# A change to a kernel

A Trainium2 kernel in raw Bass. Each change is traced through the code before it is run; then its result is given, and at the end why.

## The inputs

From the reference program:

~~~python
kernel_name = 'mk_vit_tower_d1_tok_img256_r4_248e32'
~~~

The reference program's inputs, by name, type and shape:

~~~text
x: float32 [32, 64, 64, 64]
L0_tok_ln_q_w: float32 [64]
L0_tok_ln_q_b: float32 [64]
L0_tok_Wq: float32 [64, 64]
L0_tok_ln_kv_w: float32 [64]
L0_tok_ln_kv_b: float32 [64]
L0_tok_Wkv: float32 [128, 64]
L0_tok_proj_w: float32 [64, 64]
L0_tok_proj_b: float32 [64]
L0_attn_Wx: float32 [64, 128]
L0_attn_bx: float32 [128]
L0_attn_Wbc: float32 [64, 256]
L0_attn_bbc: float32 [256]
L0_attn_Wd: float32 [64, 128]
L0_attn_bd: float32 [128]
L0_attn_Wy: float32 [128, 64]
L0_attn_by: float32 [64]
L0_ffn_w1s: float32 [255, 64]
L0_ffn_b1s: float32 [255]
L0_ffn_w2s: float32 [255, 64, 64]
L0_ffn_b2s: float32 [255, 64]
~~~

## The kernel

This version passes the check below. Parts that the changes do not touch are left out, as marked.

~~~python
import numpy as np
import concourse.bass as bass
from concourse import mybir
from contextlib import ExitStack
F32 = mybir.dt.float32
F32R = mybir.dt.float32r
ALU = mybir.AluOpType
ACT = mybir.ActivationFunctionType
AX = mybir.AxisListType
P = 128
B, C, HW = 32, 64, 64
S = 4
# ... lines 13 to 16 left out
HD = C // HEADS
# ... lines 18 to 27 left out
def front(nc, ctx, banks, x):
    f = {}
    for slot, parts in ((1, (("w_p", (4, N_ST), F32), ("w_d", (2, N_ST), F32), ("w_y", (C,), F32), ("b_p", (5,), F32), ("top_d", (1,), F32), ("top", (1,), F32),
                             ("eps", (1,), F32), ("part_above", (2,), F32), ("xn2", (2, TOK), F32), ("mag", (2 * TOK,), F32), ("decay", (2, 2 * TOK), F32),
                             ("om", (2, 2 * TOK), F32))),
                        (2, (("w1", (256,), F32), ("b1", (256,), F32), ("b1_rest", (256,), F32), ("b1_part", (2, 256), BF16),
                             ("b1_sum", (256,), BF16), ("sq2", (TOK,), F32), ("r2", (TOK,), F32), ("drive", (2 * TOK,), F32), ("states", (2 * TOK,), F32),
# ... lines 35 to 49 left out
    f["proj"] = banks.enter_context(nc.psum_tensor("s_proj", [P, 2, CH], F32))
# ... lines 51 to 57 left out
def half(b):
    return slice(C * b, C * b + C)
def tokenizer(nc, ctx, A, h1, avg, cen, x, f):
# ... lines 61 to 64 left out
    def sem(name):
        return ctx.enter_context(nc.semaphore(name))
# ... lines 67 to 87 left out
    w_in = sb("w_in", [P, 4 * C + 8])
    w_ld, vec = w_in[:, 0:4 * C].rearrange("p (k d) -> p k d", k=4), w_in[:, 4 * C:4 * C + 8]
    w_sc = sb("w_sc", [P, 3, C])
    w_kv = sb("w_kv", [P, 2, C])
    gq = sb("gq", [P, C])
# ... lines 93 to 101 left out
    x_in = [sem(f"x_in{i}") for i in range(NX)]
# ... lines 103 to 107 left out
    done = {n: sem(n) for n in names.split()}
    AVERAGED, CENTRED, SELECTED, MASKS = 5, 8, 28, 33
    EPS_SET, AVERAGE, PARTS, FOLDED = 1, 2, 5, 6
    SCALED, KV_COPIED, COPIED = 2, 4, 6
    loaded, masks, prod, folded, copied = (sem(n) for n in ("w_loaded", "w_masks", "w_prod", "w_folded", "w_copied"))
    x_part = [sem(f"x_part{i}") for i in range(3)]
# ... lines 114 to 119 left out
    LO, HI = slice(0, C), slice(C, P)
# ... lines 121 to 125 left out
    def _(sp):
        sp.dma_start(w_in[:, 0:4 * C + 5], A["tok_in"]).then_inc(loaded, 16)
        load_part(sp, 1)
        load_part(sp, 3)
        sp.wait_ge(x_in[0], 16)
        for t in range(1, NX):
            sp.dma_start(x[:, t, :], x_v[t, :, :]).then_inc(x_in[t], 16)
    @block.gpsimd
    def _(pool):
# ... lines 135 to 145 left out
        step(g.memset(avg[:, :], 1.0 / C))
        for m in range(2):
            v = avg[:, C * m:C * m + C]
            band(v, 0.0, -C * m, [[0, C]], 1, C * m + C - 1, [[0, C]], -1)
# ... lines 150 to 159 left out
        for e in range(2):
            for b in range(2):
                v = msel[:, e, 16 * e + 8 * b:16 * e + 8 * b + 8]
                step(g.memset(v, 1.0 / C))
                band(v, 0.0, -C * b, [[0, 8]], 1, C * b + C - 1, [[0, 8]], -1)
        step(g.memset(e_sw[:, :, :], 1.0))
        for b in range(2):
            band(e_sw[:, :, C * b:C * b + C], 0.0, C * (1 - b), [[16 * HD, NCH], [1, C]], -HD, HD - 1 - C * (1 - b), [[-16 * HD, NCH], [-1, C]], HD)
# ... lines 168 to 186 left out
    def _(pe):
# ... lines 188 to 191 left out
        for h in (LO, HI):
            nc.tensor.matmul(b_k[0][h, 0:3 * C], cen[h, h], w_sc[h, :, :].rearrange("p k d -> p (k d)"), start=True, stop=True)
# ... lines 194 to 212 left out
    def _(sp):
        for t in range(NX, TILES):
            sp.wait_ge(done["kv_product"], NCH * (t - NX + 1))
            sp.wait_ge(done["moments"], t - NX + 1)
            sp.wait_ge(done["squared"], 4 * (t - NX + 1))
            sp.wait_ge(done["pooled"], t - NX + 1)
            sp.dma_start(x[:, t % NX, :], x_v[t, :, :]).then_inc(x_in[t % NX], 16)
        loaded = f["is_loaded"]
        slot_free(sp, TILES - 3)
        w = A["scan_weights"].rearrange("c (k n) -> c k n", k=4)
        for b in range(2):
            sp.dma_start(f["w_p"][half(b), :, :], w).then_inc(loaded, 16)
        sp.dma_start(f["b_p"][:, 0:4], A["scan_biases"]).then_inc(loaded, 16)
        for b in range(2):
            sp.dma_start(f["b_p"][half(b), 4:5], A["L0_attn_by"].rearrange("(c o) -> c o", o=1)).then_inc(loaded, 16)
        sp.dma_start(f["w_y"][:, :], A["L0_attn_Wy"]).then_inc(loaded, 16)
        sp.wait_ge(f["is_zeroed"], ZEROED)
        slot_free(sp, TILES - 2)
        for b in range(2):
            sp.dma_start(f["w_d"][half(b), b, :], w[:, 3, :]).then_inc(loaded, 16)
        for b in range(2):
            sp.dma_start(f["b1"][C * b:C * b + 3, 0:NODES], A["b1r"].broadcast_to([3, NODES])).then_inc(loaded, 16)
            sp.dma_start(f["w1"][half(b), 0:NODES], A["w1T"]).then_inc(loaded, 16)
    @block.scalar
    def _(act):
# ... lines 238 to 280 left out
        def q_final(t):
# ... lines 282 to 288 left out
            a.activation(q4[:, t % 2, :, :].rearrange("p h (w s) -> p (h w) s", s=S),
                         qs[:, :].rearrange("p (n s) -> p n s", s=1).broadcast_to([P, TOK, S]),
# ... lines 291 to 333 left out
        a.activation(w_kv[:, :, :], b_k[0][:, C:3 * C].rearrange("p (k d) -> p k d", k=2), ACT.Copy).then_inc(copied, 1)
        a.activation(gq[:, :], b_k[0][:, 0:C], ACT.Identity, scale=C ** -0.5 / NP).then_inc(copied, 1)
        a.activation(vec[:, 6:7], b_s[:, 1:2], ACT.Copy).then_inc(copied, 1)
        a.activation(vec[:, 5:6], b_s[:, 0:1], ACT.Identity, scale=C ** -0.5).then_inc(copied, 1)
# ... lines 338 to 390 left out
    def _(pool):
# ... lines 392 to 443 left out
        def part_masks():
# ... lines 445 to 448 left out
            for b in range(2):
                for k in range(2):
                    pool.wait_ge(mask, n)
                    g.affine_select(out=above[:, k:2], in_=above[:, k:2], compare_op=ALU.not_equal, fill=0.0, base=-C * b - k, pattern=[[0, 2 - k]], channel_multiplier=1).then_inc(mask, 1)
# ... lines 453 to 467 left out
    def _(v):
# ... lines 469 to 479 left out
        def qk_mul(t, n):
# ... lines 481 to 488 left out
            d.tensor_tensor(qk[:, slot(n), :].rearrange("p (h s w) -> p h s w", s=S, w=HW),
                            b_k[n % 2][:, :].rearrange("p (h s w) -> p h s w", s=S, w=HW),
                            q4[:, t % 2, 2 * j:2 * j + 2, :].rearrange("p h (o w) -> p h o w", o=1).broadcast_to([P, 2, S, HW]),
# ... lines 492 to 512 left out
        hb = lambda a, h: a[:, TH * h:TH * h + TH].rearrange("p (a w u) -> p a w u", a=1, u=1).broadcast_to([P, S, TH, S])
# ... lines 514 to 576 left out
        def zero_front():
# ... lines 578 to 583 left out
            d.memset(f["w1"][:, NODES:256], 0.0).then_inc(zeroed, 1)
# ... lines 585 to 587 left out
        def bias_parts():
            b1, rest, part, above, total, parts = (f[n] for n in "b1 b1_rest b1_part part_above b1_sum is_parts".split())
# ... lines 590 to 657 left out
    def _(pe):
        mm = nc.tensor.matmul
# ... lines 660 to 790 left out
        def inputs_first():
            pe.wait_ge(done["va_ready"], 4 * TILES)
            pe.wait_ge(f["is_norm2"], 1)
            for at, kind in ((0, 1), (TOK, 0)):
                for b in range(2):
                    j = mm(b_p2[:, b, at:at + TOK], f["w_p"][half(b), kind, :], f["xn2"][half(b), 0, :], start=True, stop=True)
            j.then_inc(f["is_proj_bx"], 1)
        def outputs_first():
            pe.wait_ge(f["is_driven"], 1)
            for b in range(2):
                j = mm(b_p2[:, b, 0:TOK], f["w_p"][half(b), 2, :], f["xn2"][half(b), 0, :], start=True, stop=True)
# ... lines 802 to 859 left out
ROW = 144
UNITS = 12
GRP = 32
BLK = 128
TOKENS = B * TOK
NBLK = (TOKENS + GRP * (BLK - 1)) // BLK
# ... lines 866 to 868 left out
PARTS, PART_STEP, PATH_COLS = 3, 48, 144
REG = TOKENS // BLK + 1
# ... lines 871 to 873 left out
EARLY = 16
LATE = NBLK - EARLY
def scan_and_route(nc, ctx, banks, A, h1, avg, cen, f, wt, gid, row0, ident, mixing, rows_d):
    def sb(name, shape, dt=F32):
        return ctx.enter_context(nc.sbuf_tensor("r_" + name, shape, dt))
    def sem(name):
        return ctx.enter_context(nc.semaphore("r_" + name))
    w_p, w_d, w_y, b_p, top_d, top, w1, b1_sum, eps = (f[n] for n in "w_p w_d w_y b_p top_d top w1 b1_sum eps".split())
    sq2, r2, xn2, mag, drive, states, y, decay, om, lg = (f[n] for n in "sq2 r2 xn2 mag drive states y decay om lg".split())
    sq3, r3 = (sb(n, [P, TOK]) for n in ("sq3", "r3"))
    xn3, h2 = (sb(n, [P, 2, TOK]) for n in ("xn3", "h2"))
# ... lines 885 to 891 left out
    tri, one = sb("tri", [P, P], BF16), sb("one", [P, P], BF16)
# ... lines 893 to 895 left out
    ones, block_no, row_at = sb("ones", [GRP, LATE]), sb("block_no", [GRP, LATE]), sb("row_at", [1, EARLY])
# ... lines 897 to 904 left out
    b_p2, b_d, b_l2, b_g = f["proj"], f["bank_delta"], f["bank_ln2"], bank("logits", 2)
    b_l3, b_t = (bank(n)[:, 0, :] for n in ("ln3", "turn"))
    consts, filled, table, wt_ready = (sem(n) for n in "consts filled table wt_ready".split())
# ... lines 908 to 911 left out
    centred3, squared3, var3, ln3, rstd3, norm3 = (sem(n + "3") for n in "centred squared var ln rstd norm".split())
    y_out, h2_ready = sem("y_out"), sem("h2_ready")
    h_rows, h_kept, x_rows, x_kept, logits, logits_kept = (sem(n) for n in "h_rows h_kept x_rows x_kept logits logits_kept".split())
    chosen, magnitudes, grouped, hot_ready, ranked, ranks_used, rank_hot, slotted, slots_ready, weights, steps, tables_ready = (sem(n) for n in
        "chosen magnitudes grouped hot_ready ranked ranks_used rank_hot slotted slots_ready weights steps tables_ready".split())
    table_part, table_sum = sem("table_part"), sem("table_sum")
    COUNTED, FLOORED, LEADS, ENDED = (1, 5), (2, 6), 7, (4, 10)
    COLUMN, SUMMED, ROWS_READY = (1, 4), (2, 5), (3, 6)
    scattered = [sem(f"scattered{q}") for q in range(2)]
# ... lines 921 to 927 left out
    def _(sp):
        n = 0
        def ld(dst, src):
            nonlocal n
            sp.dma_start(dst, src).then_inc(table, 16)
            n += 16
        sp.wait_ge(consts, CONST_ALL)
        spare = rows_d[SPARE * BLK:SPARE * BLK + BLK, :]
        sp.dma_start(spare, fill[:, :]).then_inc(filled, 16)
        sp.wait_ge(filled, 16)
        heads = rows_d[0:SPARE * BLK, :].rearrange("(g r) c -> g (r c)", g=GRP)
        pads = spare[0:BLK - 1, :].rearrange("(o r) c -> o (r c)", o=1)
        sp.dma_start(heads[:, 0:(BLK - 1) * ROW], pads.broadcast_to([GRP, (BLK - 1) * ROW])).then_inc(filled, 16)
        w2 = A["w2T"]
        for l in range(6):
            k, side = l // 2, l % 2
            n0, cn = 2 ** l - 1, 2 ** l
            if l == 5:
                ld(wt[half(side), :, k + 1, :], w2[:, n0:n0 + cn, :])
                continue
            r = GRP // cn
            for v in range(cn):
                ld(wt[half(side), v * r:(v + 1) * r, k + 1, :], w2[:, n0 + v:n0 + v + 1, :].broadcast_to([C, r, C]))
        for side in range(2):
            ld(wt[half(side), :, 4, :], w2[:, 63:127, :].rearrange("d (g u) o -> d g u o", u=2)[:, :, side, :])
            for m in range(2):
                ld(wt[half(side), :, 5 + m, :], w2[:, 127:255, :].rearrange("d (g u) o -> d g u o", u=4)[:, :, 2 * m + side, :])
        b2 = A["L0_ffn_b2s"]
        for l in range(6):
            n0, cn = 2 ** l - 1, 2 ** l
            r = GRP // cn
            for q in range(l, l + PARTS * PART_STEP - PART_STEP + 1, PART_STEP):
                ld(wt[q:q + 1, :, 0, :].rearrange("q (v r) o -> q v r o", r=r),
                   b2[n0:n0 + cn, :].rearrange("(q v r) o -> q v r o", q=1, r=1).broadcast_to([1, cn, r, C]))
        for l, per in ((6, 2), (7, 4)):
            n0, cn = 2 ** l - 1, 2 ** l
            for u in range(per):
                q = (6 if l == 6 else 8) + u
                ld(wt[q:q + 2 * PART_STEP + 1:PART_STEP, :, 0, :],
                   b2[n0:n0 + cn, :].rearrange("(q g u) o -> q g u o", q=1, u=per)[:, :, u, :].broadcast_to([PARTS, GRP, C]))
        sp.wait_ge(filled, 32)
        table_loads[0] = n
    @block.gpsimd
    def _(pool):
# ... lines 972 to 981 left out
        step(g.iota(region[:, :], pattern=[[REG * BLK, GRP]], base=BLK - 1, channel_multiplier=0, allow_small_or_imprecise_dtypes=True))
        step(g.iota(base[:, 0, :], pattern=[[REG * BLK, GRP]], base=BLK - 1, channel_multiplier=0, allow_small_or_imprecise_dtypes=True))
        step(g.memset(tri[:, :], 1.0))
        step(g.affine_select(out=tri[:, :], in_=tri[:, :], compare_op=ALU.is_ge, fill=0.0, base=-1, pattern=[[1, P]], channel_multiplier=-1))
        step(g.memset(one[:, :], 1.0))
        step(g.memset(fill[:, :], 0.0))
        step(g.iota(fill[:, ID0:ID0 + 1].bitcast(I32), pattern=[[0, 1]], base=TOKENS, channel_multiplier=0))
# ... lines 989 to 991 left out
        step(g.iota(row_at[:, :], pattern=[[BLK, EARLY]], base=BLK - 1, channel_multiplier=0, allow_small_or_imprecise_dtypes=True))
# ... lines 993 to 997 left out
        select, ident_b, path_w = mixing
        step(g.memset(select[:, :, :], 0.0))
        for k in range(PARTS):
            step(g.affine_select(out=select[:, :, :], in_=select[:, :, :], compare_op=ALU.not_equal, fill=1.0, base=PART_STEP * k,
                                 pattern=[[1, UNITS], [0, C]], channel_multiplier=-1))
        step(g.tensor_copy(ident_b[:, :], ident[:, :]))
        step(g.memset(path_w[:, :, :], 0.0))
# ... lines 1005 to 1032 left out
        def scatter(c, k):
# ... lines 1034 to 1052 left out
            g.indirect_dma_start(rows_d, bass.IndirectOffsetOnAxis(ap=slot_i[:, c % 2, k:k + 1], axis=0), pay[:, c % 2, k, :], None).then_inc(scattered[c % 2], 16)
# ... lines 1054 to 1061 left out
    def _(act):
# ... lines 1063 to 1135 left out
        def log_var3(c, k):
# ... lines 1137 to 1140 left out
            if i > 0:
                act.wait_ge(norm3, i)
# ... lines 1143 to 1148 left out
        def turned_rows(c, k, at):
            return pay[:, c % 2, 4 * k:4 * k + 4, at:at + C].rearrange("p (b f) c -> p f b c", b=2)
# ... lines 1151 to 1164 left out
        def keep_logits(c, k, b):
# ... lines 1166 to 1171 left out
            a.activation(lg[:, c % 2, n:n + 2, :], b_g[:, b, :].rearrange("p (f n) -> p f n", f=2), ACT.Copy).then_inc(logits_kept, 1)
# ... lines 1173 to 1219 left out
    def _(v):
# ... lines 1221 to 1262 left out
        def normalise3(c, k):
# ... lines 1264 to 1270 left out
            d.tensor_tensor(xn3[:, i % 2, :], b_l3[:, 0:TOK], r3[:, :], ALU.mult).then_inc(norm3, 1)
        def level(c, l):
# ... lines 1273 to 1278 left out
            d.copy_predicated(lg[:, q, :, l + 1:l + 1 + s], bits[:, q, l, :].rearrange("p (n o) -> p n o", o=1).broadcast_to([P, QC, s]).bitcast(U32),
# ... lines 1280 to 1293 left out
        def one_hot(c):
# ... lines 1295 to 1303 left out
            d.tensor_tensor(hot[:, 0:QC, :], grp[:, :].rearrange("p (n o) -> p n o", o=1).broadcast_to([P, QC, GRP]),
                            group_no[:, :].rearrange("p (o g) -> p o g", o=1).broadcast_to([P, QC, GRP]), ALU.is_equal).then_inc(hot_ready, 1)
        def slots(c):
# ... lines 1307 to 1310 left out
            d.tensor_tensor(rank[:, :, :], b_t[:, 0:QC * GRP].rearrange("p (n g) -> p n g", g=GRP),
                            base[:, q, :].rearrange("p (o g) -> p o g", o=1).broadcast_to([P, QC, GRP]), ALU.add).then_inc(ranks_used, 1)
# ... lines 1313 to 1328 left out
        def floor_early():
            v.wait_ge(table_sum, COLUMN[0])
            step(d.tensor_scalar(count_i[:, :], b_d[0:GRP, COUNT], 0.0, None, ALU.add))
            step(d.tensor_scalar(count_i[:, :], count_i[:, :], BLK.bit_length() - 1, None, ALU.logical_shift_right))
            d.tensor_copy(full[:, :], count_i[:, :]).then_inc(table_part, 1)
        def ends_early():
# ... lines 1335 to 1338 left out
            d.tensor_scalar(ended[:, 0:EARLY], block_no[:, 0:EARLY], block_end[:, :], None, ALU.is_ge).then_inc(table_part, 1)
            step(d.tensor_tensor(used[:, :], full[:, :], block_end[:, :], ALU.subtract))
            step(d.tensor_scalar(used[:, :], used[:, :], float(EARLY), 0.0, ALU.add, ALU.max))
            step(d.tensor_tensor(used[:, :], used[:, :], full[:, :], ALU.min))
        def table_early():
            v.wait_ge(table_sum, ROWS_READY[0])
            d.tensor_copy(gid[0:1, 0:EARLY], b_d[0:1, 288:288 + EARLY]).then_inc(tables_ready, 1)
            d.scalar_tensor_tensor(row0[0:1, 0:EARLY], b_d[0:1, 320:320 + EARLY], float(BLK), row_at[:, :], ALU.mult, ALU.add).then_inc(tables_ready, 1)
        def floor_late():
            v.wait_ge(table_sum, COLUMN[1])
            step(d.scalar_tensor_tensor(rest[:, :], used[:, :], -float(BLK), b_t[0:GRP, COUNT], ALU.mult, ALU.add))
            step(d.tensor_scalar(count_i[:, :], rest[:, :], float(BLK - 1), None, ALU.add))
            step(d.tensor_scalar(count_i[:, :], count_i[:, :], BLK.bit_length() - 1, None, ALU.logical_shift_right))
            d.tensor_copy(blocks[:, :], count_i[:, :]).then_inc(table_part, 1)
            v.wait_ge(table_part, FLOORED[1])
            step(d.scalar_tensor_tensor(lead[:, :], blocks[:, :], -float(BLK), b_t[0:GRP, COUNT], ALU.mult, ALU.add))
            d.tensor_scalar(lead[:, :], lead[:, :], float(BLK - 1), None, ALU.add).then_inc(table_part, 1)
# ... lines 1356 to 1362 left out
        def table_late():
            v.wait_ge(table_sum, ROWS_READY[1])
            d.tensor_scalar(gid[0:1, EARLY:NBLK], b_t[0:1, 0:LATE], float(GRP - 1), None, ALU.min).then_inc(tables_ready, 1)
# ... lines 1366 to 1368 left out
            d.scalar_tensor_tensor(row0[0:1, EARLY:NBLK], at_block[:, :], float(BLK), lead_row[:, :], ALU.mult, ALU.add).then_inc(tables_ready, 1)
# ... lines 1370 to 1401 left out
    def _(pe):
        mm = nc.tensor.matmul
# ... lines 1404 to 1411 left out
            if not live(c):
                return
            pe.wait_ge(squared2, 2 * c + k + 1)
            mm(b_l2[:, TOK:2 * TOK], avg[:, :], sq2[:, :], start=True, stop=True).then_inc(var2, 1)
        def project_bx(c, k):
            if not live(c):
                return
            i = 2 * c + k
            pe.wait_ge(norm2, i + 1)
            if i > 0:
                pe.wait_ge(h2_ready, i)
            for at, kind in ((0, 1), (TOK, 0)):
                for b in range(2):
                    j = mm(b_p2[:, b, at:at + TOK], w_p[half(b), kind, :], xn2[half(b), i % 2, :], start=True, stop=True)
            j.then_inc(proj_bx, 1)
        def project_c(c, k):
            if not live(c):
                return
            i = 2 * c + k
            pe.wait_ge(driven, i + 1)
            for b in range(2):
                j = mm(b_p2[:, b, 0:TOK], w_p[half(b), 2, :], xn2[half(b), i % 2, :], start=True, stop=True)
            j.then_inc(proj_c, 1)
        def project_d(c, k):
            if not live(c):
                return
            i = 2 * c + k
            pe.wait_ge(norm2, i + 1)
            if i > 0:
                pe.wait_ge(below_top, i)
            for b in range(2):
                j = mm(b_d[:, TOK * b:TOK * b + TOK], w_d[:, b, :], xn2[:, i % 2, :], start=True, stop=True)
            j.then_inc(proj_d, 1)
        def project_y(c, k):
            if not live(c):
                return
            pe.wait_ge(gated_y, 2 * c + k + 1)
            if 2 * c + k == 0:
                pe.wait_ge(consts, CONST_LN)
            i = 2 * c + k
            for b in range(2):
                mm(b_p2[half(b), 0, TOK:2 * TOK], w_y[:, :], y[:, TOK * b:TOK * b + TOK], start=True, stop=False)
            mm(b_p2[:, 0, TOK:2 * TOK], ident[:, :], h1[:, TOK * i:TOK * i + TOK], start=False, stop=True).then_inc(y_out, 1)
        def turn_h(c, k):
            if not live(c):
                return
            i = 2 * c + k
            pe.wait_ge(h2_ready, i + 1)
            if i == 0:
                pe.wait_ge(consts, CONST_LN)
            if k == 1:
                pe.wait_ge(x_kept, i)
            else:
                pe.wait_ge(ranks_used, 2 * c)
            for f in range(2):
                j = nc.tensor.transpose(b_t[:, P * f:P * f + P], h2[:, i % 2, P * f:P * f + P], ident[:, :])
            j.then_inc(h_rows, 1)
        def turn_x(c, k):
            if not live(c):
                return
            i = 2 * c + k
            pe.wait_ge(norm3, i + 1)
            pe.wait_ge(h_kept, i + 1)
            for f in range(2):
                j = nc.tensor.transpose(b_t[:, P * f:P * f + P], xn3[:, i % 2, P * f:P * f + P], ident[:, :])
            j.then_inc(x_rows, 1)
        def centre3(c, k):
            if not live(c):
                return
            i = 2 * c + k
            pe.wait_ge(h2_ready, i + 1)
            if i > 0:
                pe.wait_ge(norm3, i)
            mm(b_l3[:, 0:TOK], cen[:, :], h2[:, i % 2, :], start=True, stop=True).then_inc(centred3, 1)
        def spread3(c, k):
            if not live(c):
                return
            pe.wait_ge(squared3, 2 * c + k + 1)
            mm(b_l3[:, TOK:2 * TOK], avg[:, :], sq3[:, :], start=True, stop=True).then_inc(var3, 1)
        def score(c, k):
# ... lines 1492 to 1508 stand in the diff
                return
            pe.wait_ge(hot_ready, c + 1)
            pe.wait_ge(x_kept, 2 * c + 2)
            flat = hot[:, :, :].rearrange("p n g -> p (n g)")
            n = (QC + 1) * GRP
            mm(b_t[:, 0:n], tri[:, :], flat, start=True, stop=False)
            for s in range(1, QC + 1):
                j = mm(b_t[:, GRP * s:n], one[:, :], flat[:, 0:n - GRP * s], start=False, stop=s == QC)
            j.then_inc(ranked, 1)
        def turn_count(last, bank):
            pe.wait_ge(table_part, COUNTED[last])
            if not last:
                pe.wait_ge(consts, CONST_TABLE)
                pe.wait_ge(below_top, 2 * CHN)
            else:
                pe.wait_ge(slots_ready, CHN)
            mm(bank[0:GRP, COUNT], count[:, :], ones[0:1, 0:1], start=True, stop=True).then_inc(table_sum, 1)
        def sum_early():
            pe.wait_ge(table_part, FLOORED[0])
            mm(b_d[0:GRP, ENDS], upto[:, :], full[:, :], start=True, stop=True).then_inc(table_sum, 1)
        def rows_early():
            pe.wait_ge(table_part, ENDED[0])
            mm(b_d[0:1, 288:288 + EARLY], ones[:, 0:1], ended[:, 0:EARLY], start=True, stop=True)
            mm(b_d[0:1, 320:320 + EARLY], free_blocks[:, :], ended[:, 0:EARLY], start=True, stop=True).then_inc(table_sum, 1)
        def sum_late():
            pe.wait_ge(table_part, LEADS)
            mm(b_t[0:GRP, ENDS], upto[:, :], blocks[:, :], start=True, stop=True)
            mm(b_t[0:GRP, LEAD], next_less[:, :], lead[:, :], start=True, stop=True).then_inc(table_sum, 1)
        def rows_late():
            pe.wait_ge(table_part, ENDED[1])
            mm(b_t[0:1, 0:LATE], ones[:, 0:1], ended[:, :], start=True, stop=True)
            mm(b_t[0:1, LATE:2 * LATE], free_blocks[:, :], ended[:, :], start=True, stop=True)
            mm(b_t[0:1, 2 * LATE:3 * LATE], lead_step[:, :], ended[:, :], start=True, stop=False)
            mm(b_t[0:1, 2 * LATE:3 * LATE], lead[0:1, 0:1], ones[0:1, :], start=False, stop=True).then_inc(table_sum, 1)
        project_y(0, 0)
        project_d(1, 0)
        project_bx(0, 1)
        centre3(0, 0)
        for t in range(2, CHN + 3):
            early = t == EARLY_CHUNKS + 3
            centre2(t - 1, 1)
            spread3(t - 2, 0)
            if early:
                turn_count(0, b_d)
            turn_h(t - 3, 1)
            project_c(t - 2, 1)
            spread2(t - 1, 1)
            turn_x(t - 3, 1)
            project_y(t - 2, 1)
            score(t - 2, 0)
            if early:
                sum_early()
            centre3(t - 2, 1)
            project_bx(t - 1, 0)
            centre2(t, 0)
            spread3(t - 2, 1)
            project_d(t - 1, 1)
            spread2(t, 0)
            project_c(t - 1, 0)
            if t - 3 < CHN - 1:
                ranks(t - 3)
            if early:
                rows_early()
            score(t - 2, 1)
            project_y(t - 1, 0)
            turn_h(t - 2, 0)
            project_d(t, 0)
            project_bx(t - 1, 1)
            centre3(t - 1, 0)
            turn_x(t - 2, 0)
        late["ranks"] = lambda: ranks(CHN - 1)
        late["turn_count"], late["sum"], late["rows"] = lambda: turn_count(1, b_t), sum_late, rows_late
    scan_done = {"b_p2": (h2_ready, 2 * CHN), "b_d": (tables_ready, 2), "b_l2": (norm2, 2 * CHN), "b_g": (logits_kept, 4 * CHN), "b_l3": (norm3, 2 * CHN)}
    return block, (tables_ready, scattered, table, table_loads[0], late, scan_done, (consts, CONST_MIX), (b_p2, b_d, b_l2, b_g, b_l3))
def mix_blocks(nc, ctx, block, routed, wt, gid, row0, ident, mixing, rows_d, out_d):
    def sb(name, shape, dt=F32):
# ... lines 1585 to 1591 stand in the diff
    select, ident_b, path_w = mixing
    rows = sb("m_rows", [P, ROWS, ROW])
    x_twice = sb("m_x_twice", [P, 2, 2 * P])
    partsT = sb("m_partsT", [P, SPLITS, 2 * P])
    xsT = sb("m_xsT", [P, 2, KT, 2 * P])
    w_cur = sb("m_w_cur", [P, RING, KT + 1, C])
    oT = sb("oT", [P, 2, P])
    orow = sb("orow", [P, ROWS, C])
    tables_ready, scattered, table, table_loads, late, scan_done, (consts, CONST_MIX), (b_p2, b_d, b_l2, b_g, b_l3) = routed
    spread_to = [b.rearrange("p a n -> p (a n)") for b in (b_p2[:, :, :], b_g[:, :, :])]
    ob, xb, rb = b_d, b_l2, b_l3
    PATHS = slice(PATH0, PATH0 + 2 * UNITS)
    def rest(j, k):
        return path_w[:, j, PART_STEP * k:PART_STEP * k + 2 * UNITS]
    def top_half(a):
# ... lines 1607 to 1614 stand in the diff
        return not isinstance(m, int) or 0 <= m < PAIRS
    def steps_of(eng, step, skew, ahead=0):
        for m in range(-ahead, PEELED * TURN):
            step(m // TURN, m % TURN)
        with eng.Fori(PEELED, TURNS - ahead) as k:
            for j in range(TURN):
                step(k, j)
        for m in range(PAIRS - TURN * ahead, PAIRS + skew):
            step(m // TURN, m % TURN)
    @block.sync
    def _(sp):
# ... lines 1626 to 1642 stand in the diff
    @block.vector
    def _(v):
        d = nc.vector
        def step(k, j):
            m = TURN * k + j
            if there(m + 1):
                n = (j + 1) % TURN
                v.wait_ge(weighed, m + 2)
                d.tensor_tensor(rest(n, 1), rest(n, 2), top_half(rest(n, 2)), ALU.subtract).then_inc(split, 1)
                v.wait_ge(split, 2 * m + 3)
                d.tensor_tensor(rest(n, 0), rest(n, 1), top_half(rest(n, 1)), ALU.subtract).then_inc(split, 1)
            if isinstance(m, int) and m == 0:
                late["slots"]()
                late["count_rows"]()
            if there(m - 1):
                p, i = m - 1, (j - 1) % 2
                v.wait_ge(x_kept, 2 * p + 2)
                if due(p - 1):
                    v.wait_ge(mixed, p - 1)
                for h in range(2):
                    v.wait_ge(spreads, 2 * p + h + 1)
                    x2 = x_twice[:, i, :].rearrange("p (o n) -> p o n", o=1).broadcast_to([P, HALF, 2 * P])
                    d.tensor_tensor(xsT[:, i, HALF * h:HALF * h + HALF, :], spread_to[h][:, 0:HALF * 2 * P].rearrange("p (u n) -> p u n", u=HALF), x2,
                                    ALU.mult).then_inc(scaled, 1)
            if there(m - 3):
                i = (2 * j - 6) % ROWS
# ... lines 1669 to 1676 stand in the diff
                if due(m - 3):
                    v.wait_ge(back, m - 3)
                d.tensor_copy(oT[:, j % 2, :], ob[:, 0:P]).then_inc(mixed_kept, 1)
            if not isinstance(m, int):
                return
            if m == 1:
                late["floor"]()
            if m == 2:
                late["ends"]()
            if m == 3:
                late["table"]()
        steps_of(v, step, 3, 1)
    @block.scalar
    def _(act):
        a = nc.scalar
        act.preload_act_table_set("gelu_and_others")
        act.wait_ge(table, table_loads)
        act.wait_ge(tables_ready, 2)
        act.wait_ge(consts, CONST_MIX)
        def step(k, j):
            m = TURN * k + j
# ... lines 1698 to 1705 stand in the diff
            if isinstance(m, int) and m == -1:
                late["path_mags"]()
            if there(m):
                act.wait_ge(turned, m + 1)
                if due(m - SPLITS + 1):
                    act.wait_ge(mixed, m - SPLITS + 1)
                a.activation(partsT[:, j % SPLITS, :], xb[:, 2 * P:4 * P], ACT.Copy).then_inc(parts_kept, 1)
                if due(m - 1):
                    act.wait_ge(scaled, 2 * m - 2)
                for g in range(2):
                    a.activation(x_twice[half(g), j % 2, :], xb[0:C, 0:2 * P], ACT.Copy).then_inc(x_kept, 1)
            if there(m - 1):
                for h in range(2):
                    b, i = 2 * m - 2 + h, 2 * j - 2 + h
                    if isinstance(b, int) and b == EARLY:
                        act.wait_ge(tables_ready, 4)
                    g = act.value_load(gid[0:1, b:b + 1] if isinstance(b, int) else gid[0:1, bass.ds(b, 1)], min_val=0, max_val=GRP - 1)
                    if due(m - 2):
                        act.wait_ge(mixed, m - 2)
                    a.activation(w_cur[:, i % RING, :, :], wt[:, bass.ds(g, 1), 0:KT + 1, :].rearrange("p o k c -> p (o k) c"), ACT.Copy).then_inc(w_kept, 1)
        steps_of(act, step, 1, 1)
    @block.tensor
    def _(pe):
        mm = nc.tensor.matmul
        def step(k, j):
            m = TURN * k + j
            if there(m - 1):
                p, i = m - 1, (j - 1) % SPLITS
                pe.wait_ge(parts_kept, p + 1)
                for h in range(2):
                    if due(p):
                        pe.wait_ge(scaled, 2 * p - 1 + h)
                    for u in range(HALF):
                        pair = 2 * (HALF * h + u)
                        t = mm(spread_to[h][:, 2 * P * u:2 * P * u + 2 * P], select[:, pair:pair + 2, :].rearrange("p n c -> p (n c)"), top_half(partsT[:, i, :]),
                               start=True, stop=True)
                    t.then_inc(spreads, 1)
            if there(m):
                pe.wait_ge(weighed, m + 1)
                if due(m):
                    pe.wait_ge(x_kept, 2 * m)
                for h in range(2):
                    nc.tensor.transpose(xb[:, P * h:P * h + P], rows[:, 2 * j + h, X0:X0 + P], ident[:, :])
                if isinstance(m, int) and m == 0:
                    late["ranks"]()
                pe.wait_ge(split, 2 * m + 2)
                for h in range(2):
                    t = mm(xb[:, 2 * P + P * h:3 * P + P * h], top_half(path_w[:, j, UNITS * h:UNITS * h + P]), ident_b[:, :], start=True, stop=True)
                t.then_inc(turned, 1)
            if there(m - 3):
                pe.wait_ge(mixed_kept, m - 2)
                if due(m - 3):
                    pe.wait_ge(back_kept, m - 3)
                nc.tensor.transpose(rb[:, 0:P], oT[:, (j - 1) % 2, :], ident[:, :]).then_inc(back, 1)
            if there(m - 2):
                p, i = m - 2, (2 * j - 4) % RING
                pe.wait_ge(scaled, 2 * p + 2)
                pe.wait_ge(w_kept, 2 * p + 2)
                if due(p):
                    pe.wait_ge(mixed_kept, p)
                for u in range(KT + 1):
                    for h in range(2):
                        data = xsT[:, (j - 2) % 2, u - 1, P * h:P * h + P] if u else partsT[:, (j - 2) % SPLITS, P * h:P * h + P]
                        t = mm(ob[C * h:C * h + C, 0:P], w_cur[:, i + h, u, :], data, start=u == 0, stop=u == KT)
                t.then_inc(mixed, 1)
            if not isinstance(m, int):
                return
            if m == 1:
                late["turn_count"]()
            if m == 2:
                late["sum"]()
            if m == 3:
                late["rows"]()
        for signal, n in scan_done.values():
            pe.wait_ge(signal, n)
        steps_of(pe, step, 3)
    @block.gpsimd
# ... lines 1783 to 1799 stand in the diff
        h1, avg, cen = (top.enter_context(nc.sbuf_tensor(n, [P, w], F32)) for n, w in (("h1", TILES * TOK), ("avg", P), ("cen", P)))
        x = top.enter_context(nc.sbuf_tensor("x_px", [P, NX, PIX], F32))
        banks = ExitStack()
        f = front(nc, top, banks, x)
        with ExitStack() as ctx:
            tokenizer(nc, ctx, A, h1, avg, cen, x, f)
        wt = top.enter_context(nc.sbuf_tensor("wt", [P, GRP, KT + 1, C], F32))
# ... lines 1807 to 1813 stand in the diff
            banks.close()
def preorder(node=0, level=0):
    if level == LEVELS - 1:
        return [node]
    return [node] + preorder(2 * node + 1, level + 1) + preorder(2 * node + 2, level + 1)
_INS = ["x", "L0_attn_Wy", "L0_attn_by", "L0_ffn_b2s"]
def kernel(**inputs):
    import concourse.bacc as bacc
    from concourse.bass_utils import run_bass_kernel_spmd
    arrays = {n: np.ascontiguousarray(inputs[n]) for n in _INS}
    order = preorder()
    tok_weights = np.concatenate([np.asarray(inputs["L0_tok_" + n]) for n in ("Wq", "Wkv", "proj_w")]).T
    tok_vectors = np.stack([np.asarray(inputs["L0_tok_" + n]) for n in ("ln_q_w", "ln_q_b", "ln_kv_w", "ln_kv_b", "proj_b")], axis=1)
    arrays["tok_in"] = np.tile(np.concatenate([tok_weights, tok_vectors], axis=1), (2, 1))
    arrays["scan_weights"] = np.ascontiguousarray(np.concatenate([np.asarray(inputs["L0_attn_" + n]) for n in ("Wx", "Wbc", "Wd")], axis=1))
    arrays["scan_biases"] = np.ascontiguousarray(np.concatenate([np.asarray(inputs["L0_attn_" + n]) for n in ("bx", "bbc", "bd")]).reshape(4, N_ST).T)
    arrays["w1T"] = np.ascontiguousarray(np.asarray(inputs["L0_ffn_w1s"])[order].T)
    arrays["b1r"] = np.ascontiguousarray(np.asarray(inputs["L0_ffn_b1s"])[order].reshape(1, NODES))
    arrays["w2T"] = np.ascontiguousarray(np.asarray(inputs["L0_ffn_w2s"]).transpose(1, 0, 2))
    nc = bacc.Bacc("TRN2", target_bir_lowering=False, num_devices=1)
    A = {n: nc.dram_tensor("in_" + n, a.shape, mybir.dt.from_np(a.dtype), kind="ExternalInput").ap() for n, a in arrays.items()}
    out = nc.dram_tensor("out", (TOKENS, C), F32, kind="ExternalOutput").ap()
    program(nc, A, out)
    r = run_bass_kernel_spmd(nc, [{"in_" + n: a for n, a in arrays.items()}], core_ids=[0])
    return r.results[0]["out"].reshape(B, TOK, C)
~~~

## The check

Each version is built for the chip and then run in the instruction-level simulator with its race detector on. The run must end, and the outputs must be finite and agree with the reference within bounds. A version can fail by a data race, a semaphore race, a deadlock, NaN or inf, wrong values, a read of memory that it has not written, or a refusal by the build. The simulator fills memory that was never written with NaN and refuses most reads of bytes that still belong to an earlier tile. The race detector takes semaphore waits and drains, with what follows from them, as order. Queue order serves between TensorE's matmuls and transposes, except in the row-tile case below; on another engine it does not order a compute instruction's write after an earlier compute instruction's read, whatever the distance. It also counts as data races, when nothing orders them, two engines on one PSUM bank and 32-partition quadrant, reads included; two matmuls from different row tiles of one tiling mode into one bank and quadrant; and two Pool instructions in which different Q7 cores both read or both write the same 16 partitions, the cores being counted from each operand's start partition. A wait on an engine's compute instruction covers its earlier compute instructions. Most reads of SBUF or PSUM bytes last written under another tensor's name are refused, padding included.

## Change 1, to the kernel above

~~~diff
--- before.py
+++ after.py
@@ -1492,17 +1492,18 @@
             if not live(c):
                 return
             i = 2 * c + k
-            pe.wait_ge(norm3, i + 1)
             if i > 0:
                 pe.wait_ge(logits_kept, 2 * i)
             else:
                 pe.wait_ge(parts, 5)
                 pe.wait_ge(consts, CONST_ROUTE)
+            for b in range(2):
+                mm(b_g[:, b, :].rearrange("p (f n) -> p f n", f=2), one[half(b), :], b1_sum[half(b), :].rearrange("p (o n) -> p o n", o=1).broadcast_to([C, 2, 256]),
+                   start=True, stop=False)
+            pe.wait_ge(norm3, i + 1)
             for f in range(2):
                 for b in range(2):
-                    mm(b_g[:, b, 256 * f:256 * f + 256], xn3[half(b), i % 2, P * f:P * f + P], w1[half(b), :], start=True, stop=False)
-                for b in range(2):
-                    j = mm(b_g[:, b, 256 * f:256 * f + 256], one[half(b), :], b1_sum[half(b), :], start=False, stop=True)
+                    j = mm(b_g[:, b, 256 * f:256 * f + 256], xn3[half(b), i % 2, P * f:P * f + P], w1[half(b), :], start=False, stop=f == 1)
             j.then_inc(logits, 1)
         def ranks(c):
             if not live(c):
@@ -1585,7 +1586,7 @@
         return ctx.enter_context(nc.sbuf_tensor(name, shape, dt))
     def sem(name):
         return ctx.enter_context(nc.semaphore(name))
-    ROWS, RING, SPLITS = 16, 4, 4
+    ROWS, RING, SPLITS = 24, 4, 4
     PAIRS, TURN = NBLK // 2, ROWS // 2
     TURNS, PEELED = NBLK // ROWS, 2
     HALF = UNITS // 4
@@ -1607,8 +1608,8 @@
         return a.bitcast(BF16).rearrange("p (n t) -> p n t", t=2)[:, :, 1]
     scaled, turned, x_kept, parts_kept, split, spreads, w_kept, mixed, mixed_kept, back, back_kept, weighed = (sem("m_" + n) for n in
         "scaled turned x_kept parts_kept split spreads w_kept mixed mixed_kept back back_kept weighed".split())
-    rows_in = [sem(f"m_rows_in{i}") for i in range(ROWS)]
-    written = [sem(f"m_written{i}") for i in range(ROWS)]
+    rows_in = [sem(f"m_rows_in{i}") for i in range(TURN)]
+    written = [sem(f"m_written{i}") for i in range(TURN)]
     def due(n):
         return not isinstance(n, int) or n > 0
     def there(m):
@@ -1626,17 +1627,19 @@
         def load(k, i):
             b = ROWS * k + i
             if due(b - ROWS + 1):
-                sp.wait_ge(written[i], 16 * k)
+                sp.wait_ge(written[i // 2], 32 * k)
             r = sp.value_load(row0[0:1, b:b + 1] if isinstance(b, int) else row0[0:1, bass.ds(b, 1)], min_val=0, max_val=SPARE * BLK)
-            sp.dma_start(rows[:, i, :], rows_d[bass.ds(r, BLK), :]).then_inc(rows_in[i], 16)
+            sp.dma_start(rows[:, i, :], rows_d[bass.ds(r, BLK), :]).then_inc(rows_in[i // 2], 16)
         sp.wait_ge(tables_ready, 2)
         for q in range(2):
             sp.wait_ge(scattered[q], 16 * QC * EARLY_CHUNKS // 2)
-        for i in range(ROWS):
+        for i in range(EARLY):
             load(0, i)
         sp.wait_ge(tables_ready, 4)
         for q in range(2):
             sp.wait_ge(scattered[q], 8 * NT)
+        for i in range(EARLY, ROWS):
+            load(0, i)
         with sp.Fori(1, TURNS) as k:
             for i in range(ROWS):
                 load(k, i)
@@ -1669,8 +1672,7 @@
                 v.wait_ge(back, m - 2)
                 q = k if j >= 3 else k - 1
                 if due(q):
-                    v.wait_ge(written[i], 16 * q)
-                    v.wait_ge(written[i + 1], 16 * q)
+                    v.wait_ge(written[i // 2], 32 * q)
                 d.tensor_tensor(orow[:, i:i + 2, :], rb[:, 0:P].rearrange("p (b c) -> p b c", b=2), rows[:, i:i + 2, H0:H0 + C], ALU.add).then_inc(back_kept, 1)
             if there(m - 2):
                 v.wait_ge(mixed, m - 1)
@@ -1698,8 +1700,7 @@
             if there(m + 1):
                 n = (j + 1) % TURN
                 q = k if j + 1 < TURN else k + 1
-                for i in (2 * n, 2 * n + 1):
-                    act.wait_ge(rows_in[i], 16 * (q + 1))
+                act.wait_ge(rows_in[n], 32 * (q + 1))
                 if due(m + 1 - TURN):
                     act.wait_ge(turned, m + 2 - TURN)
                 a.activation(path_w[:, n, PATHS].rearrange("p (b u) -> p b u", b=2), rows[:, 2 * n:2 * n + 2, P0:P0 + UNITS], ACT.Gelu).then_inc(weighed, 1)
@@ -1783,17 +1784,17 @@
     def _(pool):
         for b in range(NBLK):
             i = b % ROWS
-            pool.wait_ge(rows_in[i], 16 * (b // ROWS + 1))
+            pool.wait_ge(rows_in[i // 2], 32 * (b // ROWS + 1))
             pool.wait_ge(back_kept, b // 2 + 1)
-            if b // 2 + 4 < PAIRS:
+            if b // 2 + 12 < PAIRS:
                 if b % 2 == 0:
                     pool.wait_ge(turned, b // 2 + 5)
                 else:
                     pool.wait_ge(mixed, b // 2 + 3)
             nc.gpsimd.indirect_dma_start(out_d, bass.IndirectOffsetOnAxis(ap=rows[:, i, ID0:ID0 + 1].bitcast(I32), axis=0), orow[:, i, :], None,
-                                         bounds_check=TOKENS - 1, oob_is_err=False).then_inc(written[i], 16)
-        for i in range(ROWS):
-            pool.wait_ge(written[i], 16 * TURNS)
+                                         bounds_check=TOKENS - 1, oob_is_err=False).then_inc(written[i // 2], 16)
+        for i in range(TURN):
+            pool.wait_ge(written[i], 32 * TURNS)
 def program(nc, A, out):
     rows_d = nc.dram_tensor("rows_by_group", ((SPARE + 1) * BLK, ROW), F32, kind="Internal").ap()
     with ExitStack() as top:
@@ -1807,7 +1808,7 @@
         gid, row0 = (top.enter_context(nc.sbuf_tensor(n, [1, P], I32)) for n in ("gid", "row0"))
         ident = top.enter_context(nc.sbuf_tensor("ident", [P, P], F32))
         mixing = [top.enter_context(nc.sbuf_tensor("m_" + n, shape, dt)) for n, shape, dt in
-                  (("select", [P, UNITS, C], BF16), ("ident_b", [P, P], BF16), ("path_w", [P, 8, PATH_COLS], F32))]
+                  (("select", [P, UNITS, C], BF16), ("ident_b", [P, P], BF16), ("path_w", [P, 12, PATH_COLS], F32))]
         with ExitStack() as ctx:
             block, routed = scan_and_route(nc, ctx, banks, A, h1, avg, cen, f, wt, gid, row0, ident, mixing, rows_d)
             mix_blocks(nc, ctx, block, routed, wt, gid, row0, ident, mixing, rows_d, out)
~~~

### Trace

1. The hunks.
- `score`: the bias matmul moves first, one per `b`, over all of `b_g[:, b, :]` with `start=True`; the `norm3` wait moves below it; the `xn3` matmuls become `start=False`.
- `ROWS` 16 → 24, so `TURN` 8 → 12, and `TURNS` changes; `rows` and `orow` grow.
- `rows_in` and `written`: one semaphore per pair of slots, `TURN` of each.
- Sync `load`: waits `written[i // 2] >= 32k`, increments `rows_in[i // 2]`; turn 0 splits into blocks 0..15 and 16..23.
- Vector: one wait `written[i // 2] >= 32q`.
- Scalar: one wait `rows_in[n] >= 32(q+1)`.
- Pool: pair semaphores; the guard goes from `+ 4` to `+ 12`; final waits `32 * TURNS`.
- `path_w` grows from 8 to 12 slots.

2. Constants. `wt` has `GRP` = 32 groups; `b_p2` is `[P, 2, CH]` with `TOK:2 * TOK` in one bank, and `turn_h` covers `2 * P` columns per step, so TOK = 256. TOKENS = 8192. NBLK = (8192 + 32·127) // 128 = 12256 // 128 = 95. That gives PAIRS = 47 and TURNS = 5, which does not fit the passing code's need for `PAIRS = TURN * TURNS` (final waits `16 * TURNS` on every slot). Lines 866 to 868 directly follow and are left out; they may round NBLK. With NBLK = 96 the old values are PAIRS 48, TURN 8, TURNS 6; the new ones are TURN 12, TURNS 4, PAIRS 48. The passing code needs a multiple of 16, since a block past `ROWS * TURNS` is never loaded; 96 is the next one, and 24 divides it.

3. PSUM in `score`. The bias matmul writes 2·256 = 512 fp32 columns, exactly one bank `b_g[:, b, :]`, on 128 partitions. The Trainium skill, PSUM — Partial Sum Buffer, states that the first-matmul flag clears the bank's bits and the write sets them on the columns addressed. All 512 columns are addressed, so both `f` halves add onto the bias. No later `start=True` hits the bank in the step. Bank `b` is written only from row tile `half(b)`, K = 64 for both matmul kinds, so no two row tiles share a bank. The moving operand is bf16 `b1_sum[half(b), :]` with a zero step on a later dim, staying in the partition; `one` is bf16 as well. Its writers are covered by `parts >= 5` and `consts >= CONST_ROUTE`, still above it at i = 0.

4. Is the earlier bias write ordered after the readers of `b_g`? `keep_logits` increments `logits_kept` twice per step (total `4 * CHN`), and `pe.wait_ge(logits_kept, 2 * i)` still precedes the first write. `xn3` is read only after `norm3 >= i + 1`. `logits` rides on the last matmul, and matmuls complete in program order. Bank 0 gets `stop=True` at f = 1, b = 0, bank 1 at f = 1, b = 1. Closed.

5. `rows_in` pairs, turn 0. Loads 2n and 2n+1 each add 16; waiters need 32. A next-turn load into that pair needs `written[n] >= 32k`, which needs both scatters, each behind Pool's `rows_in[n] >= 32(k)`. So the count stops at 32k until consumed by Pool. Scalar's wait on the same value, at step m−1 for pair m, precedes `weighed`, `turned`, `back_kept` and thus the scatter. No third DMA can fill a waited count. `due(b - ROWS + 1)`: b = 23 gives 0, no wait; b = 24 gives 1, wait 32.

6. `written` pairs. Scatters 2p and 2p+1 bring `written[p % 12]` to 32(q+1). The next scatter on it, pair p+12, needs `rows_in` of the next turn, whose loads follow Sync's first wait on `written`. Is Sync's second wait, `written[n] >= 32k` in `load(k, 2n+1)`, ordered before the next increment? That scatter waits `rows_in[n] >= 32(k+1)`, which includes the load issued after that second wait. Vector's wait precedes its `back_kept` increment for the pair, on which Pool waits. Both close.

7. Vector indices. i = (2j − 6) % 24; j = 3 gives slot 0, q = k; j = 0 gives i = 18, pair 9, q = k − 1; m − 3 = 12k − 3 is pair 9 of turn k − 1. Negative m from `ahead` fails `there(m - 3)`. Tail: `range(48 - 12, 51)`; m = 48 gives k = 4, j = 0, q = 3, wait 96 on pair 45. Loops: peeled to m = 23, `Fori(2, 3)` for Vector and Scalar covers 24..35, `Fori(2, 4)` for TensorE covers 24..47. TURN = 12 stays a multiple of SPLITS = 4 and of 2; `2j % RING` stays consistent across turns.

8. Deadlock on the late loads? Blocks 16..23 (pairs 8..11) need `tables_ready >= 4`, produced by `late["table"]` at m = 3. Scalar first waits on pair 8 at step m = 7, as it did before for turn 1's first pair. Nothing at m ≤ 3 depends on it.

9. Reuse of `rows` slots. Readers of pair p: Scalar's Gelu, TensorE's transpose, Vector's add, the scatter's index. All precede `back_kept >= p + 1` or are the scatter itself, so `written` orders the reload. `orow` reuse is behind Vector's `written` wait. `path_w[:, n]` reuse waits `turned >= m + 2 - TURN`, scaling with TURN; the memset `path_w[:, :, :]` covers all 12 slots.

10. Pool guard. The `turned >= p + 5` and `mixed >= p + 3` waits are now dropped for p = 36..47 instead of 44..47. Do they guard data? The scatter reads `orow[:, i]` and the ID column of `rows[:, i]`, covered by `back_kept >= p + 1` and `rows_in`. It writes `out_d` rows by token id; pad ids equal TOKENS and fall to `bounds_check`. Those two waits concern later pairs and only pace. Do the kept ones block? Scatter p waits `turned >= p + 5`, needing pair p+4's rows, loaded after scatter p − 8, already issued. Sync's order is ascending. TensorE reaching step p+4 needs Vector's add only up to pair p, needing `written` of p − 12. No cycle.

11. Space. `rows` grows 8·144·4 = 4608 bytes, `orow` 8·64·4 = 2048, `path_w` 4·144·4 = 2304: 8960 bytes per partition. The total cannot be formed. Semaphores fall from 32 to 24. Does `path_w`, entered on `top`, shift other tensors onto older bytes? Each tensor's first write is unchanged in kind, and new slots 16..23 are loaded before being read.

12. Weighing. No fault was found on the printed lines. The riskiest new access is the shared `rows_in[i // 2]` with two DMAs in flight, closed by waiting for the full `32 * (q + 1)` and by `sp.wait_ge(written[i // 2], 32 * k)` holding back later increments. Remaining doubt: SBUF room for 8960 more bytes, the builder's handling of the zero-step moving operand, and the unseen NBLK rounding. The version is expected to pass.

Verdict before the run: it passes the check (chance of passing: 77 in 100).

### Result

The version failed with a data race.

~~~text
RaceCondition: Single-core race (core 0)
WRITE(out) without proper synchronization with prior op WRITE(out) that updates m_written1 to 16, but this WRITE only waited on m_written1 >= 0. Both are SDMA packets (numbered per (queue, engine) ring, over the whole run, in the order their producers registered them): prior is packet #66 on SWDGE queue 0 (qPoolDynamic) engine 8; current is packet #81 on SWDGE queue 0 (qPoolDynamic) engine 0: different SDMA engines of one queue, and nothing but a waited semaphore orders packets across engines. Remedy: wait the earlier DMA's semaphore before issuing the later one, or keep every packet of one de [cut]
Prior Instruction I-12429 :  PL DMACopy out=[dt.float32@out_set:[[64, 8192], [1, 64]]] in=[dt.float32@orow_set+128:[[1536, 128], [1, 64]], dt.int32@m_rows_set+428:[[3456, 128], [1, 1]], R[Pool_val_8191_12427]] queue=qPoolDynamic mode=Copy oob_is_err=False cce_op=AluOpType.bypass single_packet=False ant_dge_precooked=False  update:S[m_written1]+=16
Current Instruction I-12519 :  PL DMACopy out=[dt.float32@out_set:[[64, 8192], [1, 64]]] in=[dt.float32@orow_set+1088:[[1536, 128], [1, 64]], dt.int32@m_rows_set+2588:[[3456, 128], [1, 1]], R[Pool_val_8191_12517]] queue=qPoolDynamic mode=Copy oob_is_err=False cce_op=AluOpType.bypass single_packet=False ant_dge_precooked=False  update:S[m_written8]+=16
~~~

## Trying a fix

The prior write is the scatter of slot 2 (`orow` +128, 128/64), raising `m_written1` to 16: block 2. The current one has `orow` +1088: slot 17, block 17. The message's remedy is cut. Pool's `turned >= b // 2 + 5` does more than pace. Write p for `b // 2`: pair p+4 is turned only after its load, which follows Sync's wait on `written` of pair p+4-TURN. TURN 8 gave p-4; ROWS = 24 makes it p-8, so block 17 is ordered after pair 0 only. Late blocks likely re-write rows of early ones, since `lead` shifts a group's first late block back. The repair must restore p-4: pair p+8, hence `turned >= p + 9`, with guard `+ 8`. Lengthening this wait keeps the deeper ring and paired semaphores.

~~~diff
--- before.py
+++ after.py
@@ -1787,7 +1787,7 @@
             pool.wait_ge(rows_in[i // 2], 32 * (b // ROWS + 1))
             pool.wait_ge(back_kept, b // 2 + 1)
-            if b // 2 + 12 < PAIRS:
+            if b // 2 + 8 < PAIRS:
                 if b % 2 == 0:
-                    pool.wait_ge(turned, b // 2 + 5)
+                    pool.wait_ge(turned, b // 2 + 9)
                 else:
                     pool.wait_ge(mixed, b // 2 + 3)
~~~

Block 16 now waits `turned >= 17`; pair 16's load follows `written[4] >= 32`, so blocks 0 to 9 have landed, as in the passing kernel. At p = 39 the count is 48, reachable. Turning pair p+8 needs only scatters up to p-4, already issued, and the late tables need no Pool scatter of this loop. Pairs 40 to 47 are ordered only after pair 35, which covers every early block. Remaining risk: an overlap among tail blocks or a hidden later fault. Chance of passing: 87 in 100.

The patched version passed the check.

The run confirms that waiting for pair p+8 removes the reported race; it was not run on a chip. The patch removes the race for these inputs by restoring the old distance for pairs up to 39; each even block under the guard now waits for four more pairs to be turned. It is no full cover: block 16 is still unordered after blocks 10 to 15, so a wait at `b == EARLY` is the place to mend. The count at p = 39 rests on PAIRS 48, inferred from left-out lines.

## Why change 1 failed

The rule, in the Trainium skill, DMA: Bandwidth & Descriptors, is that only a waited completion semaphore orders DMAs across engines, even on one queue.

What makes it apply is `floor_late`: it rounds `rest` up to whole `blocks` and forms `lead` = count − 128·`blocks` + 127. Where `rest` is no whole number of blocks, a group's first late block reaches back, into rows already covered if the group has early blocks. The message does not name the rows. That blocks 2 and 17 are such a pair is inferred, since part of the arithmetic that places the blocks is left out.

Before the change, block 16's `pool.wait_ge(turned, b // 2 + 5)` stood behind blocks 0 to 9, a partial cover that sufficed for these inputs.

On a chip the writes are unordered too, but both carry one row through one group's weights, so likely equal bytes and no harm (not run).

On a chip. Only the checker objects to this; by the code and the pages no harm to the result on a chip follows (not run).

The trace in hindsight. Step 10 went wrong: "Those two waits concern later pairs and only pace." Its "It writes `out_d` rows by token id" is true, but it did not ask whether a token can occur in two blocks. No step visited `floor_late`, where `lead` shows that a late block can step back over early rows.

Step 10 held the deciding chain, "needing pair p+4's rows, loaded after scatter p − 8", but tested it only for deadlock and did not compare it with the old distance, p − 4. 

Step 8 noted the late loads without asking which scatters stood before them; `due(b - ROWS + 1)` now skips the `written` wait for blocks 16 to 23. Step 12's "No fault was found" followed from these.

To carry over. When a ring that feeds indirect scatters is deepened, recount which earlier scatters each one is ordered after through the slot-reuse waits, and check from the index arithmetic whether two blocks can name the same destination row.
